# A change to a kernel

A Trainium2 kernel in raw Bass for eight cores. Each change is traced through the code before it is run; then its result is given, and at the end why.

## The inputs

From the reference program:

~~~python
kernel_name = 'mk_seq_preln_d1_jaxref_2048_2ab35a'
def setup_inputs(seed: int = 0):
    np.random.seed(seed)
    _w = jnp.asarray
    def _L0_attn_setup():
        import jax, jax.numpy as jnp
        import numpy as np
        D_MODEL = 2048
        N_QUERY = 4
        N_HEAD = 8
        D_HEAD = D_MODEL // (N_QUERY * N_HEAD)
        D_KV = D_HEAD * N_HEAD
        BATCH, SEQ = (2, 2048)
        key = jax.random.key(seed)
        ks = jax.random.split(key, 5)
        w_scale = 1.0 / np.sqrt(D_MODEL).astype(np.float32)
        x = jax.random.normal(ks[0], (BATCH, SEQ, D_MODEL), jnp.float32)
        Wq = jax.random.normal(ks[1], (D_MODEL, D_MODEL), jnp.float32) * w_scale
        Wk = jax.random.normal(ks[2], (D_KV, D_MODEL), jnp.float32) * w_scale
        Wv = jax.random.normal(ks[3], (D_KV, D_MODEL), jnp.float32) * w_scale
        memory = jax.random.normal(ks[4], (D_KV, D_KV), jnp.float32) * 0.02
        memory_norm = jnp.ones((D_KV, 1), jnp.float32)
        memory_weight = jnp.ones((1,), jnp.float32)
        return dict(x=x, Wq=Wq, Wk=Wk, Wv=Wv, memory=memory, memory_norm=memory_norm, memory_weight=memory_weight)
    _L0_attn_in = _L0_attn_setup()
    def _L0_ffn_setup():
        import jax, jax.numpy as jnp
        import numpy as np
        HIDDEN = 2048
        INTER = 8192
        B, S = (4, 1024)
        def _qmatmul(x, w_int8, scale):
            y = jnp.einsum('bsh,ho->bso', x, w_int8.astype(x.dtype))
            return y * scale
        key = jax.random.key(seed)
        ks = jax.random.split(key, 7)
        x = jax.random.normal(ks[0], (B, S, HIDDEN), dtype=jnp.float32)
        w_gate = jax.random.randint(ks[1], (HIDDEN, INTER), -128, 128, dtype=jnp.int32).astype(jnp.int8)
        w_up = jax.random.randint(ks[2], (HIDDEN, INTER), -128, 128, dtype=jnp.int32).astype(jnp.int8)
        w_down = jax.random.randint(ks[3], (INTER, HIDDEN), -128, 128, dtype=jnp.int32).astype(jnp.int8)
        s_gate = jax.random.uniform(ks[4], (INTER,), dtype=jnp.float32) * 0.02 + 0.001
        s_up = jax.random.uniform(ks[5], (INTER,), dtype=jnp.float32) * 0.02 + 0.001
        s_down = jax.random.uniform(ks[6], (HIDDEN,), dtype=jnp.float32) * 0.02 + 0.001
        return {'x': x, 'w_gate': w_gate, 'w_up': w_up, 'w_down': w_down, 's_gate': s_gate, 's_up': s_up, 's_down': s_down}
    _L0_ffn_in = _L0_ffn_setup()
    _d = {
        "L0_attn_x": _L0_attn_in["x"],
        "L0_attn_Wq": _L0_attn_in["Wq"],
        "L0_attn_Wk": _L0_attn_in["Wk"],
        "L0_attn_Wv": _L0_attn_in["Wv"],
        "L0_attn_memory": _L0_attn_in["memory"],
        "L0_attn_memory_norm": _L0_attn_in["memory_norm"],
        "L0_attn_memory_weight": _L0_attn_in["memory_weight"],
        "L0_ffn_w_gate": _L0_ffn_in["w_gate"],
        "L0_ffn_w_up": _L0_ffn_in["w_up"],
        "L0_ffn_w_down": _L0_ffn_in["w_down"],
        "L0_ffn_s_gate": _L0_ffn_in["s_gate"],
        "L0_ffn_s_up": _L0_ffn_in["s_up"],
        "L0_ffn_s_down": _L0_ffn_in["s_down"],
    }
    _x0 = _d["L0_attn_x"]
    _d["L0_attn_x"] = jax.random.normal(jax.random.fold_in(jax.random.key(seed), 1), (4, 2048, 2048), dtype=_x0.dtype)
    del _x0
    return _d
~~~

## The kernel

This version passes the check below.

~~~python
import contextlib
import numpy as np
import ml_dtypes
import concourse.bass as bass
import concourse.mybir as mybir
from concourse.bass_utils import run_bass_kernel_spmd
F32 = mybir.dt.float32
BF16 = mybir.dt.bfloat16
I8 = mybir.dt.int8
I32 = mybir.dt.int32
AF = mybir.ActivationFunctionType
ALU = mybir.AluOpType
AX = mybir.AxisListType
BF = ml_dtypes.bfloat16
D = 2048
INTER = 8192
EPS = 1e-5
RD = 1.0 / 2048.0
HALF_EXP = 0x1FBD1DF5
BOUND = -1.05 / 8.0
SEM_NAMES = (
    "const", "wv", "wk", "memw", "xs0", "xs1", "xs2", "x1a", "x1b", "out",
    "ring0", "ring1", "ring2", "ring3",
    "bn", "sqrt", "apply", "tr", "trev", "kv", "kvfree", "ksq", "qsq", "vinit", "wcol", "csu",
    "fdone", "ffree", "bias", "sc", "ex", "av", "avfree", "num", "rcp", "pt", "padd", "stat",
    "emin", "eexp", "sigma", "tm", "var2", "sqrt2", "ln2", "th", "fuse", "y", "dve", "pool", "accz",
)
MEM_AT = {6: (0, 0), 9: (0, 1), 12: (0, 2), 15: (0, 3), 22: (1, 0), 25: (1, 1), 28: (1, 2), 31: (1, 3)}
ELU_AT = {p - 1: m for p, m in MEM_AT.items()}
STAT_AT = {7: (0, 0), 10: (0, 1), 13: (0, 2), 16: (0, 3), 23: (1, 0), 26: (1, 1), 29: (1, 2)}
LS_AT = 17
LN2_AT = (18, 19, 20)
V_LS = 24
V_LN = 28
def group_size(key):
    return {"q": 16, "g": 16, "u": 16, "d": 16, "md": 4, "mf": 4}.get(key[0], 1)
def pair_groups(P):
    b, i2 = divmod(P, 16)
    j = i2 + 2
    m = MEM_AT.get(P)
    md = [("md",) + m] if m else []
    mf = [("mf",) + m + (fc,) for fc in range(4)] if m else []
    if b == 0 and j < 16:
        return ([("qn", j - 1, 1)] + md + [("q", j, 0)] + mf[0:2] + [("q", j, 1)] + mf[2:4] + [("qn", j, 0)])
    if P == 14:
        return [("qn", 15, 1)]
    if P == LS_AT:
        return [("ls", 0, 0), ("ls", 0, 1)]
    return md + mf
def ffn_groups(b):
    out = []
    for qt in range(4):
        for it in range(16):
            out += [("g", b, qt, it), ("u", b, qt, it)]
        out += [("d", b, qt, dch) for dch in range(16)]
    return out
PRO_KN = [("kn", m) for m in range(10)]
POST = [("q", 0, 0), ("kn", 10), ("q", 0, 1), ("kn", 11), ("kn", 12), ("qn", 0, 0), ("q", 1, 0), ("kn", 13),
        ("kn", 14), ("kn", 15), ("q", 1, 1), ("qn", 0, 1), ("qn", 1, 0)]
PAIRS = [pair_groups(P) for P in range(32)]
FFN = [ffn_groups(0), ffn_groups(1)]
FFN_ORDER = FFN[0][:V_LS] + [("ls", 1, 0), ("ls", 1, 1)] + FFN[0][V_LS:] + FFN[1]
ORDER = PRO_KN + POST + [g for p in PAIRS for g in p] + FFN_ORDER
GI = {g: i for i, g in enumerate(ORDER)}
FV = {g: v for v, g in enumerate(FFN[0] + FFN[1])}
QI = {(j, b): 2 * j + b for j in range(16) for b in range(2)}
MI = {m: i for i, m in enumerate(MEM_AT.values())}
def steps_of(groups):
    parts = [(g, c) for g in groups for c in range(group_size(g))]
    n = len(parts)
    return [parts[k * n // 16:(k + 1) * n // 16] for k in range(16)]
FILL = [steps_of(p) for p in PAIRS]
DONE = [[g for g, c in FILL[P][k] if c == group_size(g) - 1] for P in range(32) for k in range(16)]
def av_step(kt):
    return {11: 14, 12: 15, 13: 15, 14: 16, 15: 17}.get(kt, kt + 4)
AV_AT = {}
for _P in range(32):
    for _kt in range(16):
        AV_AT.setdefault(16 * _P + av_step(_kt), []).append((_P, _kt))
KV = []
for _i in range(16):
    KV.append(("v", _i))
    if _i % 4 == 3:
        KV += [("k", _i // 4, kc) for kc in range(4)]
KVI = {g: i for i, g in enumerate(KV)}
def unit_of(key):
    return key[1] if key[0] == "q" else 16 + FV[key]
def slot_of(unit):
    return (unit + 2) % 4
def freed_by(unit):
    return ("q", unit, 1) if unit < 16 else (FFN[0] + FFN[1])[unit - 16]
def build_nc():
    nc = bass.Bass("TRN2", target_bir_lowering=False)
    x_d = nc.dram_tensor("x", [2048, D], F32, kind="ExternalInput").ap()
    xt_d = nc.dram_tensor("xt", [16, 128, 1024], F32, kind="ExternalInput").ap()
    wqt_d = nc.dram_tensor("wqt", [16, 128, 2048], F32, kind="ExternalInput").ap()
    wkt_d = nc.dram_tensor("wkt", [4, 128, 2048], F32, kind="ExternalInput").ap()
    wvt_d = nc.dram_tensor("wvt", [128, 8192], F32, kind="ExternalInput").ap()
    mem_d = nc.dram_tensor("memi", [128, 2048], F32, kind="ExternalInput").ap()
    mnorm_d = nc.dram_tensor("mnorm", [128, 512], F32, kind="ExternalInput").ap()
    mw_d = nc.dram_tensor("mw", [128, 1], F32, kind="ExternalInput").ap()
    wf_d = nc.dram_tensor("wf8", [192, 128, 2048], I8, kind="ExternalInput").ap()
    sg_d = nc.dram_tensor("sg", [128, 64], F32, kind="ExternalInput").ap()
    su_d = nc.dram_tensor("su", [128, 64], F32, kind="ExternalInput").ap()
    sd_d = nc.dram_tensor("sd", [128, 16], F32, kind="ExternalInput").ap()
    eyeb_d = nc.dram_tensor("eyeb", [128, 128], BF16, kind="ExternalInput").ap()
    blk_d = nc.dram_tensor("blk", [128, 128], BF16, kind="ExternalInput").ap()
    ones_d = nc.dram_tensor("ones", [128, 128], F32, kind="ExternalInput").ap()
    yt_d = nc.dram_tensor("yt", [16, 128, 1024], F32, kind="ExternalOutput").ap()
    with contextlib.ExitStack() as es:
        def sbt(n, shp, dt):
            return es.enter_context(nc.sbuf_tensor(n, shp, dt))
        def pst(n):
            return es.enter_context(nc.psum_tensor(n, [128, 512], F32))
        eyeb = sbt("eyeb_s", [128, 128], BF16)
        blk = sbt("blk_s", [128, 128], BF16)
        ones = sbt("ones_s", [128, 128], F32)
        mem_s = sbt("mem_s", [128, 4, 512], BF16)
        mnorm = sbt("mnorm_s", [128, 4, 128], BF16)
        mw_s = sbt("mw_s", [128, 1], F32)
        wcol = sbt("wcol", [128, 2], F32)
        epsc = sbt("epsc", [128, 1], F32)
        sg_s = sbt("sg_s", [128, 64], F32)
        su_s = sbt("su_s", [128, 64], F32)
        sd_s = sbt("sd_s", [128, 16], F32)
        bias_s = sbt("bias_s", [128, 64], F32)
        kmq = sbt("kmq", [128, 16], F32)
        kmax = sbt("kmax", [128, 4], F32)
        qm = sbt("qm", [128, 1], F32)
        bnd = sbt("bnd", [128, 1], F32)
        bst = sbt("bst", [128, 2, 24], F32)
        stat = sbt("stat", [128, 2, 8], F32)
        k_fm = sbt("k_fm", [128, 4, 2048], BF16)
        v_tm = sbt("v_tm", [128, 16, 4, 192], BF16)
        q0 = sbt("q0", [128, 16, 512], BF16)
        q1 = sbt("q1", [128, 16, 512], BF16)
        x1a = sbt("x1a", [128, 16, 512], F32)
        x1b = sbt("x1b", [128, 16, 512], F32)
        fused = sbt("fused", [128, 16, 512], BF16)
        ring = sbt("ring", [128, 4, 2048], BF16)
        et = sbt("et", [128, 10, 512], BF16)
        sigma = sbt("sigma", [128, 4, 512], BF16)
        sqb = sbt("sqb", [128, 2, 512], BF16)
        num = sbt("num", [128, 512], BF16)
        den = sbt("den", [128, 512], F32)
        rm = sbt("rm", [128, 512], F32)
        tm = sbt("tm", [128, 2, 512], F32)
        pt = sbt("pt", [128, 512], F32)
        acc = sbt("acc", [128, 2, 512], F32)
        sbank = [pst("ps%d" % i) for i in range(4)]
        avb = [pst("pav0"), pst("pav1")]
        fbank = [pst("pf0"), pst("pf1")]
        tbank = [avb[h][:].bitcast(BF16) for h in range(2)]
        S = {k: es.enter_context(nc.semaphore("s_" + k)) for k in SEM_NAMES}
        qs = [q0, q1]
        x1s = [x1a, x1b]
        lnown = x1b[:].bitcast(BF16).rearrange("p a (h t) -> p (a h) t", h=2)
        lnoth = x1a[:].bitcast(BF16).rearrange("p a (h t) -> p (a h) t", h=2)
        lnq = [lnown[:, 0:16, :], lnown[:, 16:32, :], lnoth[:, 0:16, :], lnoth[:, 16:32, :]]
        wv = q1
        wk = fused[:].rearrange("p a t -> p (a t)").rearrange("p (j f) -> p j f", f=2048)
        ring_flat = ring[:].rearrange("p s f -> p (s f)").bitcast(F32)
        xstage = [ring_flat[:, 0:2048], ring_flat[:, 2048:4096],
                  q0[:].rearrange("p a t -> p (a t)").bitcast(F32)[:, 2048:4096]]
        ringw = [ring[:, s, :].rearrange("p (c m) -> p c m", m=128) for s in range(4)]
        lnst = [et[:, 4 * s:4 * s + 4, :].rearrange("p a t -> p (a t)") for s in range(2)]
        th = et[:, 8:10, :].rearrange("p a t -> p (a t)").bitcast(F32)
        ga = sqb[:, 0, :]
        sig32 = sigma[:].rearrange("p a t -> p (a t)").bitcast(F32)
        nmean = sig32[:, 0:512]
        rstd = sig32[:, 512:1024]
        v_ev = v_tm[:].rearrange("p i a (c d) -> p i a c d", d=64)
        def run_pe(t):
            def transposes(i):
                t.wait_ge(S["apply"], i + 1)
                for h in range(2):
                    if i > 0:
                        t.wait_ge(S["trev"], 2 * i - 1 + h)
                    for c in range(8):
                        cc = 8 * h + c
                        ins = t.transpose(tbank[h][:, c * 128:(c + 1) * 128],
                                          lnst[i % 2][:, cc * 128:(cc + 1) * 128], eyeb[:])
                    ins.then_inc(S["tr"], 1)
            def project_v(i):
                gi = KVI["v", i]
                if i == 0:
                    t.wait_ge(S["wv"], 16)
                t.wait_ge(S["trev"], 2 * i + 2)
                if gi >= 4:
                    t.wait_ge(S["kvfree"], gi - 3)
                for c in range(16):
                    ins = t.matmul(sbank[gi % 4][:], lnq[i // 4][:, c, (i % 4) * 128:(i % 4 + 1) * 128],
                                   wv[:, c, :], start=(c == 0), stop=(c == 15))
                ins.then_inc(S["kv"], 1)
            def project_k(qt, kc):
                gi = KVI["k", qt, kc]
                if qt == 0 and kc == 0:
                    t.wait_ge(S["wk"], 64)
                t.wait_ge(S["kvfree"], gi - 3)
                for c in range(16):
                    ins = t.matmul(sbank[gi % 4][:], wk[:, kc, c * 128:(c + 1) * 128], lnq[qt][:, c, :],
                                   start=(c == 0), stop=(c == 15))
                ins.then_inc(S["kv"], 1)
            def part(key, c):
                kind = key[0]
                gi = GI[key]
                bank = fbank[gi % 2][:]
                n = group_size(key)
                if c == 0 and gi >= 2:
                    t.wait_ge(S["ffree"], gi - 1)
                if kind in ("q", "g", "u", "d"):
                    unit = unit_of(key)
                    if c == 0:
                        t.wait_ge(S["ring%d" % slot_of(unit)], 16 * (unit // 4 + 1))
                    w = ringw[slot_of(unit)][:, c, :]
                    if kind == "q":
                        rhs = lnq[key[2]][:, c, :]
                    elif kind in ("g", "u"):
                        if c == 0 and key[2:] == (0, 0) and kind == "g":
                            t.wait_ge(S["ln2"], 16 * (key[1] + 1))
                        rhs = qs[key[1]][:, c, :]
                    else:
                        if key[3] == 0:
                            t.wait_ge(S["fuse"], 64 * key[1] + 16 * key[2] + c + 1)
                        rhs = fused[:, c, :]
                elif kind == "kn":
                    t.wait_ge(S["ksq"], key[1] + 1)
                    w, rhs = blk[:], sigma[:, key[1] % 4, :]
                elif kind == "qn":
                    t.wait_ge(S["qsq"], QI[key[1:]] + 1)
                    w, rhs = blk[:], sqb[:, key[2], :]
                elif kind == "md":
                    if c == 0:
                        t.wait_ge(S["sigma"], 4 * MI[key[1:3]] + 4)
                    w, rhs = mnorm[:, c, :], sigma[:, c, :]
                elif kind == "mf":
                    w, rhs = mem_s[:, c, key[3] * 128:(key[3] + 1) * 128], sigma[:, c, :]
                else:
                    t.wait_ge(S["stat"], 16 * (key[1] + 1))
                    w, rhs = ones[:], acc[:, key[2], :]
                ins = t.matmul(bank, w, rhs, start=(c == 0), stop=(c == n - 1))
                if c == n - 1:
                    ins.then_inc(S["fdone"], 1)
            def group(key):
                for c in range(group_size(key)):
                    part(key, c)
            def scores(P, k):
                n = 16 * P + k
                kc = P % 4
                q = qs[P // 16]
                if k == 0:
                    t.wait_ge(S["ffree"], GI["q", P % 16, P // 16] + 1)
                if n == 0:
                    t.wait_ge(S["kvfree"], 32)
                if n >= 2:
                    t.wait_ge(S["ex"], 2 * (n - 1))
                t.matmul(sbank[2 * (n % 2)][:], k_fm[0:64, kc, k * 128:(k + 1) * 128], q[0:64, P % 16, :],
                         start=True, stop=True, tile_position=(0, 0))
                t.matmul(sbank[2 * (n % 2) + 1][:], k_fm[64:128, kc, k * 128:(k + 1) * 128], q[64:128, P % 16, :],
                         start=True, stop=True, tile_position=(64, 0)).then_inc(S["sc"], 1)
            def attend(P, kt):
                n = 16 * P + kt
                for s in range(2):
                    t.wait_ge(S["ex"], 2 * n + s + 1)
                    if kt == 0 and P > 0:
                        t.wait_ge(S["avfree"], 2 * P - 1 + s)
                    t.matmul(avb[s][:], v_tm[:, kt, P % 4, 64 * s:64 * s + 128], et[:, (2 * n + s) % 10, :],
                             start=(kt == 0), stop=(kt == 15)).then_inc(S["av"], 1)
            t.wait_ge(S["const"], 16 * 7)
            t.wait_ge(S["memw"], 32)
            transposes(0)
            for i in range(16):
                if i < 15:
                    transposes(i + 1)
                project_v(i)
                if i >= 6:
                    group(("kn", i - 6))
                if i % 4 == 3:
                    for kc in range(4):
                        project_k(i // 4, kc)
            for key in POST:
                group(key)
            t.wait_ge(S["trev"], 32)
            t.wait_ge(S["vinit"], 1)
            for P in range(32):
                for k in range(16):
                    scores(P, k)
                    for key, c in FILL[P][k]:
                        part(key, c)
                    for Pa, kt in AV_AT.get(16 * P + k, ()):
                        attend(Pa, kt)
            for at, key in enumerate(FFN_ORDER):
                group(key)
                if at == 0:
                    attend(31, 14)
                    attend(31, 15)
        def run_dve(v):
            n_own = [0]
            def own(ins):
                n_own[0] += 1
                ins.then_inc(S["dve"], 1)
                return n_own[0]
            v.memset(epsc[:], EPS)
            v.memset(v_tm[:, :, :, 64:128], 1.0).then_inc(S["vinit"], 1)
            v.wait_ge(S["wcol"], 1)
            v.tensor_scalar(out=wcol[:, 1:2], in0=wcol[:, 0:1], scalar1=-1.0, scalar2=1.0,
                            op0=ALU.mult, op1=ALU.add).then_inc(S["csu"], 1)
            v.tensor_scalar(out=sg_s[:], in0=sg_s[:], scalar1=0.5, scalar2=None,
                            op0=ALU.mult).then_inc(S["csu"], 1)
            v.wait_ge(S["csu"], 2)
            v.tensor_tensor(su_s[:], su_s[:], sg_s[:], ALU.mult).then_inc(S["csu"], 1)
            def st(i, c):
                return stat[:, i % 2, c:c + 1]
            def moments(i):
                v.wait_ge(S["xs%d" % (i % 3)], 16 * (i // 3 + 1))
                for c in range(4):
                    ins = v.bn_stats(bst[:, i % 2, 6 * c:6 * c + 6], xstage[i % 3][:, c * 512:(c + 1) * 512])
                n = own(ins)
                v.wait_ge(S["dve"], n)
                v.bn_aggr(stat[:, i % 2, 0:2], bst[:, i % 2, :]).then_inc(S["bn"], 1)
            def normalize(i):
                v.wait_ge(S["sqrt"], i + 1)
                n = own(v.reciprocal(st(i, 3), st(i, 2)))
                v.wait_ge(S["dve"], n)
                n = own(v.scalar_tensor_tensor(out=st(i, 4), in0=st(i, 0), scalar=-1.0, in1=st(i, 3),
                                               op0=ALU.mult, op1=ALU.mult))
                if i >= 2:
                    v.wait_ge(S["tr"], 2 * i - 2)
                v.wait_ge(S["dve"], n)
                v.tensor_scalar(out=lnst[i % 2], in0=xstage[i % 3], scalar1=st(i, 3), scalar2=st(i, 4),
                                op0=ALU.mult, op1=ALU.add).then_inc(S["apply"], 1)
            def k_square(m):
                qt, kc = divmod(m, 4)
                if m >= 4:
                    v.wait_ge(S["fdone"], GI["kn", m - 4] + 1)
                v.wait_ge(S["kvfree"], KVI["k", qt, kc] + 1)
                kk = k_fm[:, kc, qt * 512:(qt + 1) * 512]
                v.tensor_tensor(sigma[:, kc, :], kk, kk, ALU.mult).then_inc(S["ksq"], 1)
            def bias_of(j, b, n):
                P = 16 * b + j
                v.wait_ge(S["ffree"], n)
                n = own(v.tensor_tensor(bnd[:], qm[:], kmax[:, j % 4:j % 4 + 1], ALU.mult))
                v.wait_ge(S["dve"], n)
                n = own(v.tensor_scalar(out=bnd[:].bitcast(I32), in0=bnd[:].bitcast(I32), scalar1=1, scalar2=None,
                                        op0=ALU.logical_shift_right))
                v.wait_ge(S["dve"], n)
                n = own(v.tensor_scalar(out=bnd[:].bitcast(I32), in0=bnd[:].bitcast(I32), scalar1=HALF_EXP,
                                        scalar2=None, op0=ALU.add))
                v.wait_ge(S["dve"], n)
                for s in range(2):
                    for to in range(2):
                        ins = v.tensor_scalar(out=bias_s[64 * to:64 * to + 64, 2 * P + s:2 * P + s + 1],
                                              in0=bnd[64 * s:64 * s + 64, :], scalar1=BOUND, scalar2=None,
                                              op0=ALU.mult)
                ins.then_inc(S["bias"], 1)
            def evacuate(key):
                kind = key[0]
                gi = GI[key]
                bank = fbank[gi % 2][:]
                v.wait_ge(S["fdone"], gi + 1)
                if kind == "kn":
                    m = key[1]
                    v.reduce_max(kmq[:, (m % 4) * 4 + m // 4:(m % 4) * 4 + m // 4 + 1], bank,
                                 axis=AX.X).then_inc(S["ffree"], 1)
                    if m >= 12:
                        v.wait_ge(S["ffree"], gi + 1)
                        own(v.reduce_max(kmax[:, m - 12:m - 11], kmq[:, (m - 12) * 4:(m - 12) * 4 + 4], axis=AX.X))
                elif kind == "q":
                    j, b = key[1:]
                    if j == 0 and b == 1:
                        v.wait_ge(S["kv"], 32)
                    v.tensor_copy(qs[b][:, j, :], bank).then_inc(S["ffree"], 1)
                    if j > 0:
                        v.wait_ge(S["fdone"], GI["qn", j - 1, b] + 1)
                    v.wait_ge(S["ffree"], gi + 1)
                    v.tensor_tensor(sqb[:, b, :], qs[b][:, j, :], qs[b][:, j, :], ALU.mult).then_inc(S["qsq"], 1)
                elif kind == "qn":
                    j, b = key[1:]
                    v.wait_ge(S["dve"], n_own[0])
                    v.reduce_max(qm[:], bank, axis=AX.X).then_inc(S["ffree"], 1)
                    bias_of(j, b, gi + 1)
                elif kind == "md":
                    for c in range(4):
                        ins = v.reciprocal(rm[:, c * 128:(c + 1) * 128], bank[:, c * 128:(c + 1) * 128])
                    ins.then_inc(S["ffree"], 1)
                    v.wait_ge(S["ffree"], gi + 1)
                elif kind == "mf":
                    at = 4 * MI[key[1:3]] + key[3]
                    if at >= 2:
                        v.wait_ge(S["padd"], at - 1)
                    v.scalar_tensor_tensor(out=tm[:, at % 2, :], in0=bank, scalar=wcol[:, 0:1], in1=rm[:],
                                           op0=ALU.mult, op1=ALU.mult).then_inc(S["ffree"], 1)
                elif kind == "ls":
                    if key[2] == 0:
                        v.tensor_scalar(out=nmean, in0=bank, scalar1=-RD, scalar2=None,
                                        op0=ALU.mult).then_inc(S["ffree"], 1)
                    else:
                        v.tensor_scalar(out=rstd, in0=bank, scalar1=RD, scalar2=EPS,
                                        op0=ALU.mult, op1=ALU.add).then_inc(S["ffree"], 1)
                        v.wait_ge(S["ffree"], gi + 1)
                        n = own(v.tensor_tensor(rm[:], nmean, nmean, ALU.mult))
                        v.wait_ge(S["dve"], n)
                        v.tensor_tensor(rstd, rstd, rm[:], ALU.subtract).then_inc(S["var2"], 1)
                elif kind == "g":
                    v.wait_ge(S["th"], 64 * key[1] + 16 * key[2] + key[3] + 1)
                    v.scalar_tensor_tensor(out=ga, in0=th, scalar=1.0, in1=bank, op0=ALU.add,
                                           op1=ALU.mult).then_inc(S["ffree"], 1)
                elif kind == "u":
                    b, qt, it = key[1:]
                    v.wait_ge(S["ffree"], gi)
                    v.scalar_tensor_tensor(out=fused[:, it, :], in0=bank,
                                           scalar=su_s[:, 16 * qt + it:16 * qt + it + 1], in1=ga,
                                           op0=ALU.mult, op1=ALU.mult).then_inc(S["fuse"], 1)
                    v.wait_ge(S["fuse"], 64 * b + 16 * qt + it + 1)
                    v.engine_nop().then_inc(S["ffree"], 1)
                else:
                    b, qt, dch = key[1:]
                    v.scalar_tensor_tensor(out=x1s[b][:, dch, :], in0=bank, scalar=sd_s[:, dch:dch + 1],
                                           in1=x1s[b][:, dch, :], op0=ALU.mult, op1=ALU.add
                                           ).then_inc(S["ffree"], 1)
            def av_out(P):
                if P > 0:
                    v.wait_ge(S["pt"], P)
                v.wait_ge(S["av"], 32 * P + 31)
                v.tensor_scalar(out=num[0:64, :], in0=avb[0][0:64, :], scalar1=wcol[0:64, 1:2], scalar2=None,
                                op0=ALU.mult).then_inc(S["num"], 1)
                v.tensor_copy(den[0:64, :], avb[0][64:128, :]).then_inc(S["avfree"], 1)
                v.wait_ge(S["av"], 32 * P + 32)
                v.tensor_scalar(out=num[64:128, :], in0=avb[1][64:128, :], scalar1=wcol[64:128, 1:2], scalar2=None,
                                op0=ALU.mult).then_inc(S["num"], 1)
                v.tensor_copy(den[64:128, :], avb[1][0:64, :]).then_inc(S["avfree"], 1)
            def den_part(P, c):
                if c == 0:
                    v.wait_ge(S["avfree"], 2 * P + 2)
                v.reciprocal(den[:, c * 128:(c + 1) * 128], den[:, c * 128:(c + 1) * 128]).then_inc(S["rcp"], 1)
            def elu_min(m, i4):
                b, qg = m
                if i4 == 0:
                    prev = MI[m] - 1
                    if prev >= 0:
                        v.wait_ge(S["fdone"], GI[("mf",) + list(MI)[prev] + (3,)] + 1)
                    else:
                        v.wait_ge(S["fdone"], GI["kn", 15] + 1)
                    if b == 1 and qg == 0:
                        v.wait_ge(S["ln2"], 16)
                v.tensor_scalar(out=sigma[:, i4, :], in0=qs[b][:, 4 * qg + i4, :], scalar1=0.0, scalar2=None,
                                op0=ALU.min).then_inc(S["emin"], 1)
            def elu_max(m, i4):
                b, qg = m
                v.wait_ge(S["eexp"], 4 * MI[m] + i4 + 1)
                v.scalar_tensor_tensor(out=sigma[:, i4, :], in0=sigma[:, i4, :], scalar=-1.0,
                                       in1=qs[b][:, 4 * qg + i4, :], op0=ALU.add, op1=ALU.max
                                       ).then_inc(S["sigma"], 1)
            def ln2_scale(b):
                v.wait_ge(S["sqrt2"], b + 1)
                for c in range(4):
                    n = own(v.reciprocal(rstd[:, c * 128:(c + 1) * 128], rstd[:, c * 128:(c + 1) * 128]))
                v.wait_ge(S["dve"], n)
                n = own(v.tensor_tensor(nmean, nmean, rstd, ALU.mult))
                v.wait_ge(S["dve"], n)
            def ln2_chunk(b, c):
                if c == 0:
                    v.wait_ge(S["padd"], 16 * (b + 1))
                n = own(v.tensor_tensor(tm[:, c % 2, :], x1s[b][:, c, :], rstd, ALU.mult))
                v.wait_ge(S["dve"], n)
                v.tensor_tensor(qs[b][:, c, :], tm[:, c % 2, :], nmean, ALU.add).then_inc(S["ln2"], 1)
            v.wait_ge(S["const"], 16 * 7)
            moments(0)
            for i in range(16):
                if i < 15:
                    moments(i + 1)
                normalize(i)
                if i >= 8:
                    evacuate(("kn", i - 8))
                if i >= 5:
                    k_square(i - 5)
            evacuate(("kn", 8))
            evacuate(("kn", 9))
            for m in range(11, 14):
                k_square(m)
            for key in POST:
                evacuate(key)
                if key in (("kn", 10), ("kn", 11)):
                    k_square(key[1] + 4)
            for P in range(32):
                elu = ELU_AT.get(P)
                for k in range(16):
                    for key in DONE[16 * P + k]:
                        evacuate(key)
                    if P > 0:
                        if k == 1:
                            av_out(P - 1)
                        if 4 <= k < 8:
                            den_part(P - 1, k - 4)
                    if elu and 8 <= k < 12:
                        elu_min(elu, k - 8)
                    if elu and 10 <= k < 14:
                        elu_max(elu, k - 10)
                    if P == LS_AT and k == 15:
                        ln2_scale(0)
                    if P in LN2_AT and k >= 10:
                        c = 6 * LN2_AT.index(P) + k - 10
                        if c < 16:
                            ln2_chunk(0, c)
            for at, key in enumerate(FFN_ORDER):
                evacuate(key)
                if at == 0:
                    av_out(31)
                if 1 <= at < 5:
                    den_part(31, at - 1)
                if at == V_LN:
                    ln2_scale(1)
                if V_LN < at <= V_LN + 16:
                    ln2_chunk(1, at - V_LN - 1)
        def run_act(a):
            a.wait_ge(S["const"], 16 * 7)
            a.activation(wcol[:, 0:1], mw_s[:], AF.Sigmoid).then_inc(S["wcol"], 1)
            def root(i):
                a.wait_ge(S["bn"], i + 1)
                a.activation(stat[:, i % 2, 2:3], stat[:, i % 2, 1:2], AF.Sqrt, bias=epsc[:]).then_inc(S["sqrt"], 1)
            def tile_out(i):
                for h in range(2):
                    a.wait_ge(S["tr"], 2 * i + h + 1)
                    a.activation(lnq[i // 4][:, 8 * h:8 * h + 8, (i % 4) * 128:(i % 4 + 1) * 128],
                                 tbank[h].rearrange("p (c t) -> p c t", t=128), AF.Copy).then_inc(S["trev"], 1)
            def kv_out(key):
                gi = KVI[key]
                a.wait_ge(S["kv"], gi + 1)
                if key[0] == "v":
                    a.activation(v_ev[:, key[1], :, 0:3:2, :],
                                 sbank[gi % 4][:].rearrange("p (a c d) -> p a c d", c=2, d=64),
                                 AF.Copy).then_inc(S["kvfree"], 1)
                else:
                    a.activation(k_fm[:, key[2], key[1] * 512:(key[1] + 1) * 512], sbank[gi % 4][:],
                                 AF.Copy).then_inc(S["kvfree"], 1)
            a.wait_ge(S["vinit"], 1)
            root(0)
            for i in range(16):
                if i < 15:
                    root(i + 1)
                tile_out(i)
                if i > 0:
                    kv_out(("v", i - 1))
                    if (i - 1) % 4 == 3:
                        for kc in range(4):
                            kv_out(("k", (i - 1) // 4, kc))
            kv_out(("v", 15))
            for kc in range(4):
                kv_out(("k", 3, kc))
            for P in range(32):
                b, j = divmod(P, 16)
                elu = ELU_AT.get(P)
                for k in range(16):
                    n = 16 * P + k
                    if k == 0:
                        a.wait_ge(S["bias"], QI[j, b] + 1)
                    a.wait_ge(S["sc"], n + 1)
                    for s in range(2):
                        if n >= 5:
                            a.wait_ge(S["av"], 2 * (n - 5) + s + 1)
                        a.activation(et[:, (2 * n + s) % 10, :], sbank[2 * (n % 2) + s][:], AF.Exp,
                                     bias=bias_s[:, 2 * P + s:2 * P + s + 1], scale=0.125).then_inc(S["ex"], 1)
                    if elu and 9 <= k < 13:
                        a.wait_ge(S["emin"], 4 * MI[elu] + k - 9 + 1)
                        a.activation(sigma[:, k - 9, :], sigma[:, k - 9, :], AF.Exp).then_inc(S["eexp"], 1)
                    if P == LS_AT and k == 15:
                        a.wait_ge(S["var2"], 1)
                        a.activation(rstd, rstd, AF.Sqrt).then_inc(S["sqrt2"], 1)
            a.wait_ge(S["csu"], 3)
            for key in FFN_ORDER:
                if key[0] == "g":
                    b, qt, it = key[1:]
                    a.wait_ge(S["fdone"], GI[key] + 1)
                    if GI[key] > GI["g", 0, 0, 0]:
                        a.wait_ge(S["ffree"], GI[key] - 1)
                    a.activation(th, fbank[GI[key] % 2][:], AF.Tanh,
                                 scale=sg_s[:, 16 * qt + it:16 * qt + it + 1]).then_inc(S["th"], 1)
                elif key == ("ls", 1, 1):
                    a.wait_ge(S["var2"], 2)
                    a.activation(rstd, rstd, AF.Sqrt).then_inc(S["sqrt2"], 1)
        def run_pool(g):
            n_own = [0]
            def own(ins):
                n_own[0] += 1
                ins.then_inc(S["pool"], 1)
                return n_own[0]
            def load(unit):
                s = slot_of(unit)
                if unit < 4:
                    g.wait_ge(S["apply"], 14 if s >= 2 else 16)
                else:
                    g.wait_ge(S["fdone"], GI[freed_by(unit - 4)] + 1)
                src = wqt_d[unit] if unit < 16 else wf_d[(unit - 16) % 192]
                g.dma_start(out=ring[:, s, :], in_=src, single_packet=True).then_inc(S["ring%d" % s], 16)
            def pair_sum(P):
                b, c = divmod(P, 16)
                if c == 0:
                    g.wait_ge(S["x1a" if b == 0 else "x1b"], 16)
                g.wait_ge(S["num"], 2 * P + 2)
                g.wait_ge(S["rcp"], 4 * P + 4)
                g.wait_ge(S["pool"], n_own[0])
                n_mem = sum(1 for p in MEM_AT if p <= P)
                n_mom = sum(1 for p in STAT_AT if p <= P)
                if n_mem:
                    g.wait_ge(S["padd"], 4 * n_mem)
                if n_mom:
                    g.wait_ge(S["stat"], 4 * n_mom)
                g.tensor_tensor(pt[:], num[:], den[:], ALU.mult).then_inc(S["pt"], 1)
                g.wait_ge(S["pt"], P + 1)
                own(g.tensor_tensor(x1s[b][:, c, :], x1s[b][:, c, :], pt[:], ALU.add))
            def mem_sum(m):
                b, qg = m
                for fc in range(4):
                    at = 4 * MI[m] + fc
                    g.wait_ge(S["ffree"], GI["mf", b, qg, fc] + 1)
                    g.wait_ge(S["pool"], n_own[0])
                    c = 4 * qg + fc
                    g.tensor_tensor(x1s[b][:, c, :], x1s[b][:, c, :], tm[:, at % 2, :],
                                    ALU.add).then_inc(S["padd"], 1)
            def moments(m):
                b, qg = m
                if m == (1, 0):
                    g.wait_ge(S["fdone"], GI["ls", 0, 1] + 1)
                    g.memset(acc[:], 0.0).then_inc(S["accz"], 1)
                g.wait_ge(S["accz"], b + 1)
                g.wait_ge(S["padd"], 4 * MI[m] + 4)
                for c in range(4 * qg, 4 * qg + 4):
                    g.wait_ge(S["pool"], n_own[0])
                    if c > 0:
                        g.wait_ge(S["stat"], 16 * b + c)
                    xc = x1s[b][:, c, :]
                    own(g.tensor_tensor(pt[:], xc, xc, ALU.mult))
                    own(g.tensor_tensor(acc[:, 0, :], acc[:, 0, :], xc, ALU.add))
                    g.wait_ge(S["pool"], n_own[0])
                    g.tensor_tensor(acc[:, 1, :], acc[:, 1, :], pt[:], ALU.add).then_inc(S["stat"], 1)
            g.dma_start(out=wv[:].rearrange("p c f -> p (c f)"), in_=wvt_d[:], single_packet=True
                        ).then_inc(S["wv"], 16)
            for kc in range(4):
                g.dma_start(out=wk[:, kc, :], in_=wkt_d[kc], single_packet=True).then_inc(S["wk"], 16)
            g.dma_start(out=mem_s[:].rearrange("p c f -> p (c f)"), in_=mem_d[:]).then_inc(S["memw"], 16)
            g.dma_start(out=mnorm[:].rearrange("p c f -> p (c f)"), in_=mnorm_d[:]).then_inc(S["memw"], 16)
            g.memset(acc[:], 0.0).then_inc(S["accz"], 1)
            for unit in range(4):
                load(unit)
            for P in range(32):
                if P < 16:
                    load(P + 4)
                if P > 0:
                    pair_sum(P - 1)
                if P in MEM_AT:
                    mem_sum(MEM_AT[P])
                if P in STAT_AT:
                    moments(STAT_AT[P])
            for unit in range(20, 400):
                load(unit)
                if unit == 21:
                    pair_sum(31)
                    moments((1, 3))
        def run_sync(y):
            for dst, src in ((eyeb, eyeb_d), (blk, blk_d), (ones, ones_d), (sg_s, sg_d), (su_s, su_d),
                             (sd_s, sd_d), (mw_s, mw_d)):
                y.dma_start(out=dst[:], in_=src[:]).then_inc(S["const"], 16)
            for i in range(16):
                if i >= 3:
                    y.wait_ge(S["apply"], i - 2)
                y.dma_start(out=xstage[i % 3], in_=x_d[i * 128:(i + 1) * 128, :]).then_inc(S["xs%d" % (i % 3)], 16)
            y.wait_ge(S["kv"], 32)
            y.dma_start(out=x1a[:], in_=xt_d[:, :, 0:512].rearrange("c p t -> p c t")).then_inc(S["x1a"], 16)
            y.wait_ge(S["fdone"], GI["q", 15, 1] + 1)
            y.dma_start(out=x1b[:], in_=xt_d[:, :, 512:1024].rearrange("c p t -> p c t")).then_inc(S["x1b"], 16)
            for b in range(2):
                for dch in range(16):
                    y.wait_ge(S["ffree"], GI["d", b, 3, dch] + 1)
                    y.dma_start(out=yt_d[dch, :, b * 512:(b + 1) * 512], in_=x1s[b][:, dch, :]
                                ).then_inc(S["out"], 16)
            y.wait_ge(S["out"], 16 * 32)
        with nc.Block() as block:
            block.tensor(run_pe)
            block.vector(run_dve)
            block.scalar(run_act)
            block.sync(run_sync)
            block.gpsimd(run_pool)
    return nc
_NC_CACHE = []
def kernel(L0_attn_x, L0_attn_Wq, L0_attn_Wk, L0_attn_Wv, L0_attn_memory,
           L0_attn_memory_norm, L0_attn_memory_weight, L0_ffn_w_gate,
           L0_ffn_w_up, L0_ffn_w_down, L0_ffn_s_gate, L0_ffn_s_up,
           L0_ffn_s_down):
    x = np.asarray(L0_attn_x, np.float32)
    Wq = np.asarray(L0_attn_Wq, np.float32)
    Wk = np.asarray(L0_attn_Wk, np.float32)
    Wv = np.asarray(L0_attn_Wv, np.float32)
    memory = np.asarray(L0_attn_memory, np.float32)
    mnorm = np.asarray(L0_attn_memory_norm, np.float32)
    mw = np.asarray(L0_attn_memory_weight, np.float32)
    wg8 = np.asarray(L0_ffn_w_gate, np.int8)
    wu8 = np.asarray(L0_ffn_w_up, np.int8)
    wd8 = np.asarray(L0_ffn_w_down, np.int8)
    sg = np.asarray(L0_ffn_s_gate, np.float32)
    su = np.asarray(L0_ffn_s_up, np.float32)
    sd = np.asarray(L0_ffn_s_down, np.float32)
    wqt = np.ascontiguousarray(
        Wq.T.reshape(16, 128, 16, 128).transpose(2, 1, 0, 3).reshape(16, 128, 2048))
    wkt = np.ascontiguousarray(
        Wk.T.reshape(16, 128, 4, 128).transpose(2, 1, 0, 3).reshape(4, 128, 2048))
    wvt = np.ascontiguousarray(
        Wv.T.reshape(16, 128, 512).transpose(1, 0, 2).reshape(128, 8192))
    memt = np.ascontiguousarray(
        memory.reshape(4, 128, 512).transpose(1, 0, 2).reshape(128, 2048))
    mnt = np.ascontiguousarray(np.broadcast_to(
        mnorm[:, 0].reshape(4, 128).T.reshape(128, 4, 1), (128, 4, 128)).reshape(128, 512))
    mwb = np.ascontiguousarray(np.broadcast_to(mw.reshape(1, 1), (128, 1)))
    wgt = wg8.reshape(16, 128, 64, 128).transpose(2, 1, 0, 3).reshape(4, 16, 1, 128, 2048)
    wut = wu8.reshape(16, 128, 64, 128).transpose(2, 1, 0, 3).reshape(4, 16, 1, 128, 2048)
    wgu = np.concatenate([wgt, wut], axis=2).reshape(4, 32, 128, 2048)
    wdt = wd8.reshape(4, 16, 128, 16, 128).transpose(0, 3, 2, 1, 4).reshape(4, 16, 128, 2048)
    wf8 = np.ascontiguousarray(np.concatenate([wgu, wdt], axis=1).reshape(192, 128, 2048))
    sgt = np.ascontiguousarray(sg.reshape(64, 128).T)
    sut = np.ascontiguousarray(su.reshape(64, 128).T)
    sdt = np.ascontiguousarray(sd.reshape(16, 128).T)
    eyeb = np.eye(128, dtype=BF)
    blk = np.zeros((128, 128), BF)
    blk[0:64, 0:64] = 1
    blk[64:128, 64:128] = 1
    ones = np.ones((128, 128), np.float32)
    if not _NC_CACHE:
        _NC_CACHE.append(build_nc())
    nc = _NC_CACHE[0]
    in_maps = []
    for core in range(8):
        b, h = core // 2, core % 2
        xb = x[b]
        if h == 0:
            xc = xb
        else:
            xc = np.concatenate([xb[1024:2048], xb[0:1024]], axis=0)
        xt = np.ascontiguousarray(xc[0:1024].T.reshape(16, 128, 1024))
        in_maps.append(dict(
            x=np.ascontiguousarray(xc), xt=xt, wqt=wqt, wkt=wkt, wvt=wvt, memi=memt,
            mnorm=mnt, mw=mwb, wf8=wf8, sg=sgt, su=sut, sd=sdt,
            eyeb=eyeb, blk=blk, ones=ones))
    res = run_bass_kernel_spmd(nc, in_maps, core_ids=list(range(8)))
    out = np.empty((4, 2048, 2048), np.float32)
    for core in range(8):
        b, h = core // 2, core % 2
        yt = np.asarray(res.results[core]["yt"], np.float32)
        out[b, h * 1024:(h + 1) * 1024, :] = yt.reshape(2048, 1024).T
    return out
~~~

## The check

Each version is built for the chip and then run in the instruction-level simulator with its race detector on. The run must end, and the outputs must be finite and agree with the reference within bounds. A version can fail by a data race, a semaphore race, a deadlock, NaN or inf, wrong values, a read of memory that it has not written, or a refusal by the build. The simulator fills memory that was never written with NaN and refuses most reads of bytes that still belong to an earlier tile. The race detector takes semaphore waits and drains, with what follows from them, as order. Queue order serves between TensorE's matmuls and transposes, except in the row-tile case below; on another engine it does not order a compute instruction's write after an earlier compute instruction's read, whatever the distance. It also counts as data races, when nothing orders them, two engines on one PSUM bank and 32-partition quadrant, reads included; two matmuls from different row tiles of one tiling mode into one bank and quadrant; and two Pool instructions in which different Q7 cores both read or both write the same 16 partitions, the cores being counted from each operand's start partition. A wait on an engine's compute instruction covers its earlier compute instructions. Most reads of SBUF or PSUM bytes last written under another tensor's name are refused, padding included.

## Change 1, to the kernel above

~~~diff
--- before.py
+++ after.py
@@ -141,7 +141,6 @@
         et = sbt("et", [128, 10, 512], BF16)
         sigma = sbt("sigma", [128, 4, 512], BF16)
         sqb = sbt("sqb", [128, 2, 512], BF16)
-        num = sbt("num", [128, 512], BF16)
         den = sbt("den", [128, 512], F32)
         rm = sbt("rm", [128, 512], F32)
         tm = sbt("tm", [128, 2, 512], F32)
@@ -166,6 +165,7 @@
         lnst = [et[:, 4 * s:4 * s + 4, :].rearrange("p a t -> p (a t)") for s in range(2)]
         th = et[:, 8:10, :].rearrange("p a t -> p (a t)").bitcast(F32)
         ga = sqb[:, 0, :]
+        avs = [fused[:, 12 + 2 * s:14 + 2 * s, :].rearrange("p a t -> p (a t)").bitcast(F32) for s in range(2)]
         sig32 = sigma[:].rearrange("p a t -> p (a t)").bitcast(F32)
         nmean = sig32[:, 0:512]
         rstd = sig32[:, 512:1024]
@@ -408,6 +408,8 @@
                 elif kind == "u":
                     b, qt, it = key[1:]
                     v.wait_ge(S["ffree"], gi)
+                    if (b, qt, it) == (0, 0, 12):
+                        v.wait_ge(S["pt"], 64)
                     v.scalar_tensor_tensor(out=fused[:, it, :], in0=bank,
                                            scalar=su_s[:, 16 * qt + it:16 * qt + it + 1], in1=ga,
                                            op0=ALU.mult, op1=ALU.mult).then_inc(S["fuse"], 1)
@@ -420,18 +422,16 @@
                                            ).then_inc(S["ffree"], 1)
             def av_out(P):
                 if P > 0:
-                    v.wait_ge(S["pt"], P)
-                v.wait_ge(S["av"], 32 * P + 31)
-                v.tensor_scalar(out=num[0:64, :], in0=avb[0][0:64, :], scalar1=wcol[0:64, 1:2], scalar2=None,
-                                op0=ALU.mult).then_inc(S["num"], 1)
-                v.tensor_copy(den[0:64, :], avb[0][64:128, :]).then_inc(S["avfree"], 1)
-                v.wait_ge(S["av"], 32 * P + 32)
-                v.tensor_scalar(out=num[64:128, :], in0=avb[1][64:128, :], scalar1=wcol[64:128, 1:2], scalar2=None,
-                                op0=ALU.mult).then_inc(S["num"], 1)
-                v.tensor_copy(den[64:128, :], avb[1][0:64, :]).then_inc(S["avfree"], 1)
+                    v.wait_ge(S["pt"], 2 * P)
+                for s in range(2):
+                    v.wait_ge(S["av"], 32 * P + 31 + s)
+                    v.tensor_copy(avs[s], avb[s][:]).then_inc(S["avfree"], 1)
+                v.wait_ge(S["avfree"], 2 * P + 2)
+                v.tensor_copy(den[0:64, :], avs[0][64:128, :]).then_inc(S["num"], 1)
+                v.tensor_copy(den[64:128, :], avs[1][0:64, :]).then_inc(S["num"], 1)
             def den_part(P, c):
                 if c == 0:
-                    v.wait_ge(S["avfree"], 2 * P + 2)
+                    v.wait_ge(S["num"], 2 * P + 2)
                 v.reciprocal(den[:, c * 128:(c + 1) * 128], den[:, c * 128:(c + 1) * 128]).then_inc(S["rcp"], 1)
             def elu_min(m, i4):
                 b, qg = m
@@ -527,9 +527,11 @@
                 gi = KVI[key]
                 a.wait_ge(S["kv"], gi + 1)
                 if key[0] == "v":
+                    if key[1] == 0:
+                        a.wait_ge(S["csu"], 1)
                     a.activation(v_ev[:, key[1], :, 0:3:2, :],
                                  sbank[gi % 4][:].rearrange("p (a c d) -> p a c d", c=2, d=64),
-                                 AF.Copy).then_inc(S["kvfree"], 1)
+                                 AF.Copy, scale=wcol[:, 1:2]).then_inc(S["kvfree"], 1)
                 else:
                     a.activation(k_fm[:, key[2], key[1] * 512:(key[1] + 1) * 512], sbank[gi % 4][:],
                                  AF.Copy).then_inc(S["kvfree"], 1)
@@ -596,7 +598,7 @@
                 b, c = divmod(P, 16)
                 if c == 0:
                     g.wait_ge(S["x1a" if b == 0 else "x1b"], 16)
-                g.wait_ge(S["num"], 2 * P + 2)
+                g.wait_ge(S["avfree"], 2 * P + 2)
                 g.wait_ge(S["rcp"], 4 * P + 4)
                 g.wait_ge(S["pool"], n_own[0])
                 n_mem = sum(1 for p in MEM_AT if p <= P)
@@ -605,8 +607,11 @@
                     g.wait_ge(S["padd"], 4 * n_mem)
                 if n_mom:
                     g.wait_ge(S["stat"], 4 * n_mom)
-                g.tensor_tensor(pt[:], num[:], den[:], ALU.mult).then_inc(S["pt"], 1)
-                g.wait_ge(S["pt"], P + 1)
+                g.wait_ge(S["accz"], 2 if P >= 23 else 1)
+                g.tensor_tensor(pt[0:64, :], avs[0][0:64, :], den[0:64, :], ALU.mult).then_inc(S["pt"], 1)
+                g.wait_ge(S["pt"], 2 * P + 1)
+                g.tensor_tensor(pt[64:128, :], avs[1][64:128, :], den[64:128, :], ALU.mult).then_inc(S["pt"], 1)
+                g.wait_ge(S["pt"], 2 * P + 2)
                 own(g.tensor_tensor(x1s[b][:, c, :], x1s[b][:, c, :], pt[:], ALU.add))
             def mem_sum(m):
                 b, qg = m
~~~

### Trace

Step 1. Hunks in order.
- The `num` tensor (bf16, 512 columns) is removed.
- `avs[s]` is added: rows 12–13 (s=0) and 14–15 (s=1) of `fused`, flattened and viewed as F32 [128, 512].
- The "u" evacuation gains `wait_ge(S["pt"], 64)` at key (0, 0, 12).
- `av_out` now copies both whole PSUM banks to `avs`, raises `avfree`, waits, then copies the denominators to `den` and raises `num`. Its entry wait becomes `pt` 2P.
- `den_part` waits on `num` instead of `avfree`.
- `kv_out` for "v" waits `csu` 1 at tile 0 and scales by `wcol[:, 1:2]`.
- `pair_sum` waits `avfree` instead of `num`, adds an `accz` wait, and splits the multiply into two 64-partition instructions with two `pt` increments.

Step 2. Shape and bytes of `avs`. `fused[:, 12:14, :]` is 2×512 bf16 = 2048 bytes, contiguous, so 512 F32, starting 12×1024 = 12288 bytes into the row, a multiple of 4. `avb[s][:]` is [128, 512] F32, so the shapes agree. SBUF use falls by 1 KiB per partition.

Step 3. Who else holds those bytes early? `wk` is the same tensor `fused`; `wk[:, 3, :]` is elements 6144–8191, exactly rows 12–15. Its last reader is `project_k(3, 3)` on TensorE. The first `avs` write is `av_out(0)` at pair 1, k=1, after `wait_ge(S["av"], 31)`. Those attends come later in the TensorE queue than `project_k`, and a wait covers an engine's earlier instructions. The `wk` DMA is ordered through TensorE's `wait_ge(S["wk"], 64)`. No stale-name read arises: the tensor name is the same, and every byte of `avs` is rewritten before it is read.

Step 4. Who holds them late? In the FFN, `fused[:, it, :]` for it = 0..11 misses rows 12–15; it = 12 is the first overlap, and its key has `it` last, so (0, 0, 12) is matched. `pt` reaches 2×32 = 64 only after both halves of `pair_sum(31)`. DVE's own last reads of `avs`, the den copies of P=31, are covered by `wait_ge(S["num"], 64)` in `den_part(31, 0)`, at FFN position 1. Rows 13–15 follow on the same queue behind the waits. Later quarters and batch 1 come after, and `avs` is not used again.

Step 5. Can the `pt` 64 wait hang? u12 is at position 27 of `FFN_ORDER` (24 groups, two "ls", g12, u12). Pool reaches `pair_sum(31)` after `load(21)`, which needs `fdone` of the group of unit 17, u(0,0,0), position 1. `pair_sum(31)` needs `avfree` 64 (DVE position 0) and `rcp` 128 (DVE positions 1–4). The "ls" groups at 24 and 25 already need `stat` 32, from `moments((1, 3))`, queued after `pair_sum(31)`. So `pt` is 64 before u12 is computed.

Step 6. `av_out` counts. For P=0 it has no `pt` wait; s=0 waits `av` 31 (kt=15, s=0), s=1 waits `av` 32. For P=7 the entry wait is `pt` 14, and pairs 0..6 give 14. For P=31 it is 62. The `avs` write after Pool's read of the previous pair is closed by this wait. `den` was read by the same Pool instructions, and those followed `rcp` 4P, so the reciprocals are also finished.

Step 7. PSUM release. `avfree` now rises after the whole bank has been copied, and nothing reads the bank afterwards. `attend(P, 0)` waits `2 * P - 1 + s`: for P=1, s=0 that is 1, the first copy of pair 0; s=1 needs 2. While DVE copies bank 0, TensorE may still be writing `avb[1]`, which is another bank. The bank conflict suspicion is answered by these counts.

Step 8. DVE read-after-write. The Trainium skill's VectorE page says the pipeline DRAIN alone does not make a same-engine read safe. `wait_ge(S["avfree"], 2 * P + 2)` precedes the den copies; `num` 2P+2 precedes the first reciprocal. Both are full counts. The den copies take one input, so moving partitions 64–127 to 0–63 raises no two-input quadrant question.

Step 9. Values. For s=0 the weights are columns 0:128 of a `v_tm` block: even V, then ones, so rows 64–127 hold the sum. For s=1 rows 0–63 hold the sum and 64–127 odd V. `den[0:64]` takes `avs[0][64:128]` and `den[64:128]` takes `avs[1][0:64]`, as needed. The factor 1−w now multiplies V only: `v_ev[..., 0:3:2, :]` picks 64-blocks 0 and 2, so the ones stay unscaled. The numerator carries the factor exactly once, and stays fp32 until Pool's product.

Step 10. The `scale` operand. `wcol[:, 1:2]` is [128, 1] F32 in SBUF; the skill's ScalarE page allows scale as a per-partition pointer operand. Copy is reached through special operand handling there, and the bias keeps its default. `csu` increments come from DVE in order: first `wcol`, then `sg_s`, then `su_s`; value 1 means the `wcol` write finished. DVE issues it at the start, after ACT's Sigmoid has raised `wcol`; ACT waits only later, in `kv_out(("v", 0))`. There is no cycle.

Step 11. Pool's split. The second multiply starts every operand at 64, so core 0 serves partitions 64–79, where full-width instructions use core 4. The skill's GPSIMD page says consecutive Pool instructions are no barrier between cores. Which earlier full-width instructions could still run?
- `x1s` adds and the two `own` moment operations: `wait_ge(S["pool"], n_own[0])`.
- `mem_sum` adds: `padd` 4·n_mem.
- the last moment adds: `stat` 4·n_mom.
- the `acc` memsets: `accz`.

Step 12. Those counts by hand. `pair_sum(P)` runs in Pool's trip P+1, before that trip's `mem_sum` and `moments`. For P=7, `mem_sum` of trip 6 and `moments` of trip 7 are behind it: n_mem=1, n_mom=1, so 4 and 4, exact. The second memset is issued in trip 23, after `pair_sum(22)`, so P=22 waits 1 and P=23 waits 2: the threshold 23 fits. P=31: padd 32, stat 28, accz 2, with `moments((1, 3))` still ahead.

Step 13. Following instructions. `wait_ge(S["pt"], 2 * P + 2)` stands before the full-width `x1s` add, so everything after it is ordered behind both halves. `pt[0:64]` overwrites what earlier reads used; `pool` and `stat` cover them. Both inputs of each half share partitions, and no operand is PSUM.

Step 14. Weighing. No fault was found. The riskiest new access is Pool's multiply at partitions 64–127, done by cores 0–3; it is closed before by the `pool`/`padd`/`stat`/`accz` waits and after by `g.wait_ge(S["pt"], 2 * P + 2)`. Next is the reuse of `fused` rows 12–15, closed by `v.wait_ge(S["pt"], 64)`. A small doubt remains over the builder's handling of Copy with a pointer scale. The forecast is a pass.

Verdict before the run: it passes the check (chance of passing: 90 in 100).

### Result

The version passed the check. It also gave the right result on a Trainium2 chip.

## Why change 1 passed

A near version failed with a data race:

~~~text
RaceCondition: Serialization hazard (Pool instruction with Q7 core 4 writing SBUF partitions 64-79 then Pool instruction with Q7 core 0 writing SBUF partitions 64-79): the earlier instruction is Pool instruction #12 and engine Pool is only synchronized with Pool instructions through #4 when the current instruction issues; two Q7 cores both reading, or both writing, the same 16 SBUF partitions at the same time can corrupt data and hang the Pool engine (seen on trn2 hardware). Make the Pool engine wait for the earlier instruction's completion before it issues the current one.
Earlier instruction:
[cut]
~~~

From that version to this one:

~~~diff
--- before.py
+++ after.py
@@ -608,5 +608,7 @@
                 if n_mom:
                     g.wait_ge(S["stat"], 4 * n_mom)
+                g.wait_ge(S["accz"], 2 if P >= 23 else 1)
                 g.tensor_tensor(pt[0:64, :], avs[0][0:64, :], den[0:64, :], ALU.mult).then_inc(S["pt"], 1)
+                g.wait_ge(S["pt"], 2 * P + 1)
                 g.tensor_tensor(pt[64:128, :], avs[1][64:128, :], den[64:128, :], ALU.mult).then_inc(S["pt"], 1)
                 g.wait_ge(S["pt"], 2 * P + 2)
~~~

The easiest place to break is Pool's multiply on `pt[64:128, :]`. Its operands start at 64 and span 64 partitions, so Q7 core 0 writes partitions 64-79, which core 4 writes in a full-width Pool instruction. The message states the rule: two Q7 cores both writing the same 16 partitions need a completion wait between them. The GPSIMD page likewise says consecutive Pool instructions are no barrier.

At P=0 the older waits leave a gap. `g.wait_ge(S["pool"], n_own[0])` waits for 0, and `n_mem` and `n_mom` are 0; `avfree` and `rcp` come from DVE, which had not waited on the full-width `g.memset(acc[:], 0.0)`. The near version lacked `g.wait_ge(S["accz"], 2 if P >= 23 else 1)` and `g.wait_ge(S["pt"], 2 * P + 1)`. Its message reports core 4, then core 0, writing 64-79, with Pool synchronized only through #4. The printed part of the message does not name the pair, but the code leaves only one: this memset and the second half at P=0. That memset is the eighth instruction that `run_pool` issues, which fits #12 after #4. From P=1 on, `g.wait_ge(S["pt"], 2 * P + 2)` of the first pair covers it, and every later full-width Pool instruction is covered by a `pool`, `padd`, `stat` or `accz` wait before the next second half.

The `accz` wait closes it. The `pt` wait also would, since a wait on the first half covers Pool's earlier instructions; either line alone is not run. After P=0, `pool`, `padd` and `stat` cover the full-width work.

The trace in hindsight. The forecast was right. Steps 11 and 12 decided it: they found core 0 serving partitions 64–79, listed the `acc` memsets among the possible partners, and closed them with `accz`. The recounts hold: at P=31 `padd` 32, `stat` 28, `accz` 2; `pt` reaches 64; u12 stands at position 27; `wk[:, 3, :]` is rows 12–15 of `fused`. Step 12 samples P=7, 22, 23 and 31 but not P=0, the one pair where `accz` stands without help from the other three counts; its value there is 1, as the code has it. The doubt left in step 14, Copy with a pointer scale, is settled by the check and by the chip run.

To carry over. When a full-width Pool operation is split into partition halves, count the cores from each operand's start and list every earlier full-width Pool instruction, setup memsets included. Then check on the first trip, where running counts are still 0, that a completion wait covers each of them.
